# Five GIN layers with edge features over a 3125-node graph

A Trainium2 kernel in raw Bass, and a series of changes to it. Each change is traced through the code, then its result is given.

The first block walks 175 strips of 18 destination columns, in which edge counts gather in PSUM and are evacuated into `adj`, 25 source tiles by 3150 columns, while GpSimd adds the diagonal with `add_own`. Meanwhile ScalarE normalises `x_st` and writes the fp16 high pieces of the features to `hp`, and GpSimd and VectorE subtract to get the low pieces. The last tile has only 53 rows, so slot 0 of that tile keeps its high piece at partitions 0–52 and its low piece at 64–116 (`half_of`), and the sync engine copies the matching `adj` rows to `UPPER`, chunk by chunk. TensorE starts the first layer's aggregation in the same strip loop, from strip 74, and a later block runs the layers. Semaphores such as `s_ev`, `s_own`, `s_copy`, `s_hi` and `hp_done` order the engines, and a branch on `general` recounts edges by another path.

## The inputs

The reference program's inputs, by name, type and shape:

~~~text
x: float32 [3125, 128]
src: int32 [103125]
dst: int32 [103125]
edge_attr_16: float32 [103125, 16]
L0_gnn_W1: float32 [5, 256, 256]
L0_gnn_B1: float32 [5, 256]
L0_gnn_BNW: float32 [5, 256]
L0_gnn_BNB: float32 [5, 256]
L0_gnn_W2: float32 [5, 128, 256]
L0_gnn_B2: float32 [5, 128]
L0_gnn_EW: float32 [5, 128, 16]
L0_gnn_EB: float32 [5, 128]
~~~

## The kernel

This version passes the check below. Parts that the changes do not touch are left out, as marked.

~~~python
import concourse.bass as bass
from concourse import mybir
from contextlib import ExitStack
P = 128
N_NODES, D = 3125, 128
N_EDGES, EDGE_F = 103125, 16
HID = 2 * D
LAYERS = 5
EPS = 1e-5
NODE_TILES = -(-N_NODES // P)
LAST_ROWS = N_NODES - (NODE_TILES - 1) * P
REC = 1 + EDGE_F
EXACT = 256
GW = 6
SG = 3
SC = SG * GW
COLS = 25 * 7 * SC
STRIPS = COLS // SC
GROUPS = COLS // GW
CHUNKS = 7
CW = COLS // CHUNKS
CSTRIPS = CW // SC
T = 2
WIN = T * P
STEP = 8
AW = NODE_TILES * GW
SLOTS = 2
CNT_BANKS = 3
FIRSTS = -(-N_EDGES // WIN) - 1
LIN = (FIRSTS + 1) * WIN
PAIRS = LIN + WIN
FAR = 1 << 20
GB = 106
BLOCKS = -(-GROUPS // GB)
ROW_TILES = 33
RUN = 11
TILES = ROW_TILES * NODE_TILES
STEPS = -(-(-(-N_EDGES // P)) // RUN)
DW = 40
LEAD = 2
ATTR_PARTS = ((0, 2), (2, 6), (6, 12), (12, 18), (18, 25))
SELF_TILE = TILES
BATCH = 5
PAD_TILES = TILES + NODE_TILES
BATCHES = PAD_TILES // BATCH
UNITS = -(-NODE_TILES // 4)
UW = 4 * P
TERMS = 6
SK = TERMS * REC
PIECES = 2
UPPER = 64
LN_SCALE = 1024.0
TOP = 2.0 ** 14
ALU = mybir.AluOpType
ACT = mybir.ActivationFunctionType
F32, BF16, FP16, I32 = mybir.dt.float32, mybir.dt.bfloat16, mybir.dt.float16, mybir.dt.int32
AX = mybir.AxisListType
W1A, W2T, B1, BNW, BNB, B2 = 0, 256, 512, 514, 516, 518
WP_COLS = 646
W1B, EWB = 0, 256
MP_COLS = 256 + SK
PLUS1, S_A, S_B, M_A, M_B, EPSC, ZERO, STACK = 0, 1, 2, 3, 4, 5, 6, 8
C_COLS = STACK + SK
ds = bass.ds
STAGE, DST_AT, TAB_AT, X_AT, ATTR_AT = 616, 1640, 1706, 1772, 2028
COUNT_AT, KEYS_AT, KEYS_OUT_AT = 0, 8, 9
MOMENTS_AT, SD_AT, SHIFT_AT, NORM_AT = 18, 24, 26, 27
AGG0_AT, AGG0_SPAN = 74, 100
class Steps:
    def __init__(self, engine, sem, base=0):
        self.engine, self.sem, self.base, self.n = engine, sem, base, 0
    def then(self, ins):
        self.n += 1
        ins.then_inc(self.sem, 1)
        self.engine.wait_ge(self.sem, self.base + self.n)
def window_of(i, q):
    return P * (i // 3) + 43 * (i % 3) + 4 * q - 17
def last_step(c):
    return max(i for i in range(STEPS) if window_of(i, 0) < (c + 1) * CW)
def step_strip(i):
    return max(i - LEAD, 0)
# ... lines 82 to 90 left out
def agg0_steps(u):
    n = CHUNKS * NODE_TILES - NODE_TILES
    return [(j // NODE_TILES, j % NODE_TILES) for j in range(n) if AGG0_AT + j * AGG0_SPAN // n == u]
def gin_program(nc, x, first, dst_lin, pair_lin, src, dst, attr, consts, wpack, mpack, out, rest_dram):
    assert COLS % CHUNKS == 0 and CW % SC == 0 and CHUNKS % 2 == 1 and UNITS % 2 == 1
    assert SG * AW <= 512 and PAD_TILES % BATCH == 0 and TILES * P >= N_EDGES and STEPS * RUN <= TILES
    with ExitStack() as whole:
        def sem(name):
            return whole.enter_context(nc.semaphore(name))
        def sb(ctx, name, shape, dt):
            return ctx.enter_context(nc.sbuf_tensor(name, shape, dt))
        banks = [whole.enter_context(nc.psum_tensor(f"bank{i}", [P, 512], F32)) for i in range(8)]
# ... lines 103 to 113 left out
        flag = sb(whole, "flag", [1, 1], I32)
        def half_of(s):
            return hp[UPPER * s:UPPER * s + LAST_ROWS, NODE_TILES - 1, 0, :]
        def pieces_of(k):
            return range(PIECES if k < NODE_TILES - 1 else 1)
        def units(view, u):
            return view[:, 4 * u:min(4 * u + 4, NODE_TILES)]
        def rest_view(c):
            return h1[:, 0, :].bitcast(BF16)[:, ds(c * (2 * CW), CW)]
# ... lines 123 to 126 left out
        with ExitStack() as ctx:
# ... lines 128 to 143 left out
            def carver():
                cut = [0]
                def carve(n, dt=BF16):
                    a = cut[0]
                    cut[0] += n if dt == BF16 else 2 * n
                    assert cut[0] <= 2 * (COLS - MP_COLS)
                    v = h1_words[:, a:cut[0]]
                    return v if dt == BF16 else v.bitcast(dt)
                return carve
# ... lines 153 to 166 left out
            def row_st(b):
                return words[0:GB, 3 * b, s0:s0 + WIN]
            def hi_st(b):
                return words[0:GB, 3 * b, s0 + WIN:s0 + 2 * WIN]
            def pair_st(b):
                return words[0:GB, 3 * b + 1, s0:s0 + 2 * WIN]
            def rel_st(b):
                return wordsf[0:GB, 3 * b + 2, s0:s0 + WIN]
            def lo_st(b):
                return adj[0:GB, 3 * b + 2, STAGE + 2 * WIN:STAGE + 3 * WIN]
            def a_st(b):
                return adj[0:GB, 3 * b + 2, STAGE + 3 * WIN:STAGE + 4 * WIN]
            first_i = words[:, 3 * BLOCKS, s0:s0 + FIRSTS]
            def less_st(b):
                return wordsf[0:GB, 3 * BLOCKS + 1 + b, s0:s0 + FIRSTS]
# ... lines 182 to 232 left out
            PIECES_OWN = diag_pieces()
            def out_view(u):
                return adj[:, :, ds(u * SC, SC)].rearrange("p k (g m) -> p g k m", g=SG)
            def bank_view(b):
                return cnt_ps[b][:, 0:SG * AW].rearrange("p (g k m) -> p g k m", g=SG, m=GW)
            def equal(out, values, key, n, j):
                pairs = values[:, 0:n].rearrange("p (c t) -> p c t", t=2)
                return nc.vector.tensor_tensor(out.rearrange("p (j c t) -> p j c t", j=j, t=2),
                                               pairs.unsqueeze(1).to_broadcast([P, j, n // 2, 2]),
                                               key.unsqueeze(2).to_broadcast([P, j, n // 2, 2]), ALU.is_equal)
            def agg0_products(k, c, bank, stop):
                for s in pieces_of(k):
                    last = nc.tensor.matmul(bank[:, 0:CW], hp[:, k, s, :], adj[:, k, ds(c * CW, CW)],
                                            start=(k == 0 and s == 0), stop=stop and s == pieces_of(k)[-1])
                return last
            def stack(w):
                return nc.tensor.matmul(stack_ps[0:SK, 0:w], cst[0:REC, STACK:STACK + SK], sums[:, 0:w],
                                        start=True, stop=True, skip_group_check=True)
            def take_off(diag, w):
                return nc.tensor.matmul(stack_ps[0:SK, 0:w], diag[:, :], piece[:, 0:w], start=False, stop=True,
                                        skip_group_check=True)
            def stacked_out(out, w):
                return nc.scalar.activation(out, stack_ps[0:SK, 0:w], ACT.Identity, bias=cst[0:SK, PLUS1:PLUS1 + 1])
            with nc.Block() as block:
                @block.sync
                def _(sp):
                    sp.dma_start(first_i, first.partition_broadcast(P)).then_inc(s_first, 16)
                    sp.dma_start(cst[:, :], consts).then_inc(l_c, 16)
                    def attr_rows(m):
                        a, b = ATTR_PARTS[m]
                        sp.dma_start(attr_i[:, a:b, :],
                                     attr[:, a * ROW_TILES * REC:b * ROW_TILES * REC].rearrange(
                                         "p (k x) -> p k x", k=b - a)).then_inc(s_attr[m], 16)
                    sp.wait_ge(s_row[0], 16)
                    sp.dma_start(dst_st, dst[:, 0:TILES].rearrange("p (k t) -> p k t", k=NODE_TILES)).then_inc(s_dst, 16)
                    attr_rows(0)
                    sp.wait_ge(s_pair[0], 16)
                    for m in range(1, len(ATTR_PARTS)):
                        attr_rows(m)
                    sp.dma_start(wp[:, :], wpack[0]).then_inc(l_wp, 16)
                    sp.dma_start(mp, mpack[0]).then_inc(l_mp, 16)
                    for c in range(CHUNKS):
                        sp.wait_ge(s_own, sum(b <= (c + 1) * CW for _, _, b in PIECES_OWN))
                        sp.wait_ge(s_ev, (c + 1) * CSTRIPS)
                        if c >= 1:
                            sp.wait_ge(s_copy, 16 * c)
                        sp.dma_start(adj[UPPER:UPPER + LAST_ROWS, NODE_TILES - 1, c * CW:(c + 1) * CW],
                                     adj[0:LAST_ROWS, NODE_TILES - 1, c * CW:(c + 1) * CW]).then_inc(s_copy, 16)
                    sp.wait_ge(s_copy, 16 * CHUNKS)
                @block.gpsimd
                def _(pool):
                    nc.gpsimd.iota(thr[:, :], [[GW * GB, BLOCKS]], base=0, channel_multiplier=GW,
                                   allow_small_or_imprecise_dtypes=True).then_inc(s_thr, 1)
                    nc.gpsimd.memset(x_st[:, NODE_TILES - 1, :], 0.0).then_inc(s_zero, 1)
                    nc.gpsimd.memset(ident[:, :], 0.0).then_inc(s_ident0, 1)
                    nc.gpsimd.memset(ones[:, :], 1.0)
                    nc.gpsimd.iota(iota_a[:, :].rearrange("p (k m) -> p k m", m=GW), [[STEP, NODE_TILES], [1, GW]], base=0,
                                   channel_multiplier=0, allow_small_or_imprecise_dtypes=True)
                    nc.gpsimd.iota(iota_lo[:, :], [[1, P]], base=0, channel_multiplier=0,
                                   allow_small_or_imprecise_dtypes=True)
                    nc.gpsimd.iota(iota_d, [[1, DW]], base=0, channel_multiplier=0,
                                   allow_small_or_imprecise_dtypes=True).then_inc(s_iota, 1)
                    pool.wait_ge(s_ident0, 1)
                    nc.gpsimd.affine_select(out=ident[:, :], in_=ident[:, :], compare_op=ALU.not_equal, fill=1.0,
                                            base=0, pattern=[[-1, P]], channel_multiplier=1).then_inc(s_ident, 1)
                    def rows(b):
                        pool.wait_ge(s_lidx, 1 if b == 0 else 2)
                        nc.gpsimd.indirect_dma_start(row_st(b), None, dst_lin.rearrange("(r w) -> r w", w=WIN),
                                                     bass.IndirectOffsetOnAxis(row_i[0:GB, b:b + 1], 0)
                                                     ).then_inc(s_row[b], 16)
                    def pairs(b):
                        pool.wait_ge(s_start, b + 1)
                        nc.gpsimd.indirect_dma_start(pair_st(b), None, pair_lin,
                                                     bass.IndirectOffsetOnAxis(start_i[0:GB, b:b + 1], 0)
                                                     ).then_inc(s_pair[b], 16)
                    def low_piece(i):
                        pool.wait_ge(s_hi, i + 1)
                        nc.gpsimd.tensor_tensor(units(hp, i)[:, :, 1, :], units(x_st, i), units(hp, i)[:, :, 0, :],
                                                ALU.subtract).then_inc(hp_done, 1)
                    def add_own(n):
                        k, a, b = PIECES_OWN[n]
                        pool.wait_ge(s_ev, -(-b // SC))
                        nc.gpsimd.tensor_tensor(adj[:, k, a:b], adj[:, k, a:b], ident[:, a - k * P:b - k * P],
                                                ALU.add).then_inc(s_own, 1)
                    rows(0)
                    nc.gpsimd.iota(tab.rearrange("p k (r q) -> p k r q", r=3), [[P, NODE_TILES], [43, 3], [4, RUN]],
                                   base=-17, channel_multiplier=0,
                                   allow_small_or_imprecise_dtypes=True).then_inc(s_tab, 1)
                    pairs(0)
                    for b in range(1, BLOCKS):
                        rows(b)
                    for b in range(1, BLOCKS):
                        pairs(b)
                    n = 0
                    for u in range(STRIPS):
                        if u >= NORM_AT + 4 and (u - NORM_AT) % 4 == 0 and (u - NORM_AT) // 4 < UNITS:
                            low_piece((u - NORM_AT) // 4 - 1)
                        while n < len(PIECES_OWN) and PIECES_OWN[n][2] <= (u + 1) * SC:
                            add_own(n)
                            n += 1
                    assert n == len(PIECES_OWN)
                    pool.wait_ge(s_own, len(PIECES_OWN))
                @block.vector
                def _(dve):
                    V = nc.vector
                    steps = Steps(dve, s_chain)
                    def dst_one_hots(i):
                        if i >= SLOTS:
                            dve.wait_ge(s_step, i - 1)
                        k, t = i // 3, (i % 3) * RUN
                        V.tensor_tensor(dst_oh[:, i % SLOTS, :].rearrange("p (q w) -> p q w", q=RUN),
                                        iota_d.unsqueeze(1).to_broadcast([P, RUN, DW]),
                                        rel_d[:, k, t:t + RUN].unsqueeze(2).to_broadcast([P, RUN, DW]),
                                        ALU.is_equal).then_inc(s_doh, 1)
                    def starts(b):
                        dve.wait_ge(s_row[b], 16)
                        steps.then(V.tensor_scalar(rel_st(b), row_st(b), thr[0:GB, b:b + 1], None, ALU.is_lt, ALU.add,
                                                   accum_out=count2[0:GB, b:b + 1]))
                        V.scalar_tensor_tensor(start_i[0:GB, b:b + 1], count1[0:GB, b:b + 1], float(WIN),
                                               count2[0:GB, b:b + 1], ALU.mult, ALU.add).then_inc(s_start, 1)
                    def keys(b):
                        dve.wait_ge(s_pair[b], 16)
                        pair = pair_st(b).rearrange("p (e c) -> p e c", c=2)
                        V.tensor_scalar(hi_st(b), pair[:, :, 0], 7, 3, ALU.logical_shift_right, ALU.logical_shift_left)
                        steps.then(V.tensor_scalar(rel_st(b), pair[:, :, 1], thr[0:GB, b:b + 1], -1.0, ALU.subtract, ALU.max))
                        V.scalar_tensor_tensor(lo_st(b), hi_st(b), -float(P // STEP), pair[:, :, 0], ALU.mult,
                                               ALU.add).then_inc(s_key, 1)
                        V.scalar_tensor_tensor(a_st(b), rel_st(b), float(GW), hi_st(b), ALU.min, ALU.add).then_inc(s_key, 1)
# ... lines 361 to 388 left out
                    for u in range(STRIPS):
# ... lines 390 to 399 left out
                            if u == COUNT_AT + 2 * b:
                                starts(b)
                            if u == KEYS_AT + 2 * b:
                                keys(b)
                        if MOMENTS_AT <= u < MOMENTS_AT + 5:
                            for k in range(5 * (u - MOMENTS_AT), 5 * (u - MOMENTS_AT) + 5):
                                last = V.bn_aggr(ln_mv[:, k, :], ln_stats[:, k, :])
                            if u == MOMENTS_AT + 4:
                                last.then_inc(s_mv, 1)
                        if u == NORM_AT + 4 * UNITS + 1:
                            dve.wait_ge(s_hi, UNITS)
                            V.tensor_tensor(half_of(1), x_st[0:LAST_ROWS, NODE_TILES - 1, :], half_of(0),
                                            ALU.subtract).then_inc(hp_done, 1)
                        if u == SHIFT_AT:
                            dve.wait_ge(s_sd, 1)
                            steps.then(V.reciprocal(ln_inv, ln_sd))
                            steps.then(V.tensor_scalar(ln_rstd, ln_inv, LN_SCALE, None, ALU.mult))
                            V.scalar_tensor_tensor(ln_shift, ln_mv[:, :, 0], -1.0, ln_rstd, ALU.mult, ALU.mult
                                                   ).then_inc(s_sh, 1)
                    dve.wait_ge(s_ev, STRIPS)
                    V.tensor_reduce(totp[:, :], tot[:, :], AX.X, ALU.add).then_inc(s_tot, 1)
                    dve.wait_ge(s_s6, CHUNKS)
                    V.tensor_reduce(deg_stat[:, 0:1], s6[0:1, :], AX.X, ALU.add)
                    steps.then(V.tensor_reduce(deg_stat[:, 1:2], s6[0:1, :], AX.X, ALU.max))
                    V.tensor_scalar(deg_stat[:, 2:3], deg_stat[:, 0:1], float(N_EDGES + COLS), None, ALU.not_equal)
                    steps.then(V.tensor_scalar(deg_stat[:, 3:4], deg_stat[:, 1:2], float(EXACT), None, ALU.is_ge))
                    dve.wait_ge(s_all, 1)
# ... lines 427 to 431 left out
                def _(pe):
# ... lines 433 to 485 left out
                    for u in range(STRIPS):
# ... lines 487 to 502 left out
                            if u == step_strip(last_step(c)) + 6:
                                pe.wait_ge(s_pc, 2 * c + 2)
                                take_off(diag_b, CW).then_inc(s_stk, 1)
                        for c, k in agg0_steps(u):
                            if k == 0:
                                pe.wait_ge(s_own, sum(b <= (c + 1) * CW for _, _, b in PIECES_OWN))
                                pe.wait_ge(hp_done, UNITS)
                                if c >= 2:
                                    pe.wait_ge(s_agg0_ev, c - 1)
                            if k == NODE_TILES - 1:
                                pe.wait_ge(s_copy, 16 * (c + 1))
                            last = agg0_products(k, c, agg0_ps[c % 2], k == NODE_TILES - 1)
                            if k == NODE_TILES - 1:
                                last.then_inc(s_agg0, 1)
                    c = CHUNKS - 1
                    pe.wait_ge(s_own, len(PIECES_OWN))
                    pe.wait_ge(s_agg0_ev, c - 1)
                    for k in range(NODE_TILES):
                        if k == NODE_TILES - 1:
                            pe.wait_ge(s_copy, 16 * CHUNKS)
                        last = agg0_products(k, c, agg0_ps[c % 2], k == NODE_TILES - 1)
                        if k == NODE_TILES // 2:
# ... lines 525 to 529 left out
                def _(act):
                    def keys_out(b):
                        act.wait_ge(s_tr, b + 1)
                        for n, out in enumerate((key_lo, key_a)):
                            src_ps = agg0_ps[b % 2][:, n * T * GB:(n + 1) * T * GB].rearrange("p (j g) -> p g j", j=T)
                            nc.scalar.activation(out[:, b * GB:(b + 1) * GB], src_ps.unsqueeze(3).to_broadcast([P, GB, T, 2]),
                                                 ACT.Copy).then_inc(s_kout, 1)
                    def normalise(k):
                        nc.scalar.activation(x_st[:, k, :], x_st[:, k, :], ACT.Relu, bias=ln_shift[:, k:k + 1],
                                             scale=ln_rstd[:, k:k + 1]).then_inc(s_y, 1)
                    def high_piece(i):
                        act.wait_ge(s_y, min(4 * i + 4, NODE_TILES))
                        nc.scalar.activation(units(hp, i)[:, :, 0, :], units(x_st, i), ACT.Copy).then_inc(s_hi, 1)
                    def chunk_out(c):
                        act.wait_ge(s_agg0, c + 1)
                        nc.scalar.activation(agg0[:, c * CW:(c + 1) * CW], agg0_ps[c % 2][:, 0:CW],
                                             ACT.Copy).then_inc(s_agg0_ev, 1)
# ... lines 547 to 621 left out
            s_gload = sem("general_rest_loaded")
            s_gcopy = sem("general_last_tile_copied")
            s_gfree = sem("general_rest_buffer_free")
            s_gagg = sem("general_chunk")
            s_gagg_ev = sem("general_chunk_out")
            GCHAIN = 3
            with nc.If(general > 0):
                with nc.Block() as block:
                    @block.sync
                    def _(sp):
                        def load(t):
                            sp.dma_start(g_src, src[:, ds(t * BATCH, BATCH)]).then_inc(s_gw, 16)
                            sp.dma_start(g_d, dst[:, ds(t * BATCH, BATCH)]).then_inc(s_gw, 16)
                            sp.dma_start(g_attr, attr[:, ds(t * (BATCH * REC), BATCH * REC)]).then_inc(s_gw, 16)
                        with sp.Fori(0, STRIPS) as u:
                            load(0)
                            with sp.Fori(1, BATCHES) as t:
                                sp.wait_ge(s_gcnt, u * BATCHES + t)
                                load(t)
                            sp.wait_ge(s_grest, u + 1)
                            sp.dma_start(rest_dram.rearrange("p (k c) -> p k c", k=NODE_TILES)[:, :, ds(u * SC, SC)],
                                         rest.rearrange("p (k m) -> p k m", k=NODE_TILES)).then_inc(s_gst, 16)
                        sp.wait_ge(s_gst, 16 * STRIPS)
                        sp.wait_ge(s_gev, STRIPS)
                        last_rest = rest_dram[:, (NODE_TILES - 1) * COLS:NODE_TILES * COLS]
                        sp.dma_start(last_rest[UPPER:UPPER + LAST_ROWS, :], last_rest[0:LAST_ROWS, :]).then_inc(s_gcopy, 16)
                        sp.wait_ge(s_gcopy, 16)
                        sp.dma_start(adj[UPPER:UPPER + LAST_ROWS, NODE_TILES - 1, :],
                                     adj[0:LAST_ROWS, NODE_TILES - 1, :]).then_inc(s_gcopy, 16)
                        sp.wait_ge(s_gcopy, 32)
                        with sp.Fori(0, CHUNKS) as c:
                            with sp.Fori(0, NODE_TILES) as k:
                                sp.wait_ge(s_gfree, c * NODE_TILES + k + 1)
                                sp.dma_start(rest_view(0), rest_dram[:, ds(k * COLS + c * CW, CW)]).then_inc(s_gload, 16)
                    @block.gpsimd
                    def _(pool):
                        nc.gpsimd.iota(g_first, [[GW, SG]], base=0, channel_multiplier=0,
                                       allow_small_or_imprecise_dtypes=True)
                        nc.gpsimd.iota(g_iota, [[1, SC]], base=0, channel_multiplier=0,
                                       allow_small_or_imprecise_dtypes=True).then_inc(s_gset, 1)
                    @block.vector
                    def _(dve):
                        V = nc.vector
                        dve.wait_ge(s_gset, 1)
                        with dve.Fori(0, STRIPS) as u:
                            with dve.Fori(0, BATCHES) as t:
                                steps = Steps(dve, s_gch, (u * BATCHES + t) * GCHAIN)
                                dve.wait_ge(s_gw, (u * BATCHES + t + 1) * 48)
                                three = [P, SG, BATCH]
                                V.tensor_scalar(g_hi, g_src, 7, 3, ALU.logical_shift_right, ALU.logical_shift_left)
                                steps.then(V.tensor_tensor(g_rel, g_d.unsqueeze(1).to_broadcast(three),
                                                           g_first.unsqueeze(2).to_broadcast(three), ALU.subtract))
                                V.scalar_tensor_tensor(g_klo, g_hi.unsqueeze(2).to_broadcast([P, BATCH, 2]), -float(P // STEP),
                                                       g_src.unsqueeze(2).to_broadcast([P, BATCH, 2]), ALU.mult, ALU.add)
                                steps.then(V.tensor_scalar(g_clip, g_rel, -1.0, float(GW), ALU.max, ALU.min))
# ... lines 677 to 688 left out
                            V.tensor_scalar(g_first, g_first, float(SC), None, ALU.add).then_inc(s_gnext, 1)
                            dve.wait_ge(s_gev, u + 1)
                            for g in range(SG):
                                last = V.tensor_tensor(
# ... lines 693 to 698 left out
                    def _(pe):
                        def batch(u, t, first_batch):
                            pe.wait_ge(s_goh, u * BATCHES + t + 1)
                            for g in range(SG):
                                for j in range(BATCH):
                                    n = g * BATCH + j
                                    nc.tensor.matmul(cnt_ps[0][:, g * AW:(g + 1) * AW], g_lo[:, j * P:(j + 1) * P],
                                                     g_a[:, n * AW:(n + 1) * AW], start=(first_batch and n == 0),
                                                     stop=(j == BATCH - 1), skip_group_check=True)
                            for j in range(BATCH):
                                last = nc.tensor.matmul(att_ps[0][0:REC, 0:SC], g_attr[:, j * REC:(j + 1) * REC],
                                                        g_dst[:, j * SC:(j + 1) * SC], start=(first_batch and j == 0),
                                                        stop=(j == BATCH - 1), skip_group_check=True)
                            last.then_inc(s_gcnt, 1)
                        with pe.Fori(0, STRIPS) as u:
                            batch(u, 0, True)
                            with pe.Fori(1, BATCHES) as t:
                                batch(u, t, False)
                            pe.wait_ge(s_gev, u + 1)
                            stack(SC).then_inc(s_gstack, 1)
                            pe.wait_ge(s_gpc, 2 * u + 1)
                            take_off(diag_a, SC).then_inc(s_gstack, 1)
                            pe.wait_ge(s_gpc, 2 * u + 2)
                            take_off(diag_b, SC).then_inc(s_gstack, 1)
                            pe.wait_ge(s_grest, u + 1)
                            pe.wait_ge(s_gs6, u + 1)
                        pe.wait_ge(s_gcopy, 32)
                        pe.sem_inc(s_gfree, 1)
                        with pe.Fori(0, CHUNKS) as c:
                            for k in range(NODE_TILES):
                                agg0_products(k, c, agg0_ps[0], False)
                            for k in range(NODE_TILES):
                                pe.wait_ge(s_gload, (c * NODE_TILES + k + 1) * 16)
                                for s in pieces_of(k):
                                    last = nc.tensor.matmul(agg0_ps[0][:, 0:CW], hp[:, k, s, :], rest_view(0), start=False,
                                                            stop=(k == NODE_TILES - 1))
                                last.then_inc(s_gfree, 1)
# ... lines 736 to 739 left out
                    def _(act):
                        with act.Fori(0, STRIPS) as u:
                            act.wait_ge(s_gcnt, (u + 1) * BATCHES)
                            nc.scalar.activation(out_view(u), bank_view(0), ACT.Copy)
                            nc.scalar.activation(sums[:, 0:SC], att_ps[0][0:REC, 0:SC], ACT.Copy).then_inc(s_gev, 1)
                            act.wait_ge(s_gstack, 3 * u + 1)
                            stacked_out(piece[:, 0:SC], SC).then_inc(s_gpc, 1)
# ... lines 747 to 753 left out
        with ExitStack() as ctx:
# ... lines 755 to 797 left out
            BN_STEPS = 4
            WSTEPS = 16
            def tiles_of(u):
                return 1 if u == UNITS - 1 else 4
            def rows_of(u):
                return LAST_ROWS if u == UNITS - 1 else P
            def unit_view(half, u):
                k, r = tiles_of(u), rows_of(u)
                if u == UNITS - 1:
                    return aggT[0:r, half * D:(half + 1) * D].rearrange("p (k f) -> p k f", k=k)
                return h1[0:r, half, u * UW:u * UW + k * P].rearrange("p (k f) -> p k f", k=k)
            def w2_view(u):
                k, r = tiles_of(u), rows_of(u)
                return w2_ps[u % 2][0:r, 0:k * P].rearrange("p (k f) -> p k f", k=k)
            def hp_view(u, piece):
                k, r = tiles_of(u), rows_of(u)
                return hp[0:r, u * 4:u * 4 + k, piece, :]
            def later(l):
                return not (isinstance(l, int) and l == 0)
            with nc.Block() as block:
                @block.sync
                def _(sp):
                    def load_layer(l):
                        sp.wait_ge(hp_done, (l + 1) * UNITS)
                        sp.dma_start(mp, mpack[ds(l, 1)].rearrange("a p c -> (a p) c")).then_inc(l_mp, 16)
                        sp.dma_start(wp[:, :], wpack[ds(l, 1)].rearrange("a p c -> (a p) c")).then_inc(l_wp, 16)
# ... lines 824 to 836 left out
                    for u in range(UNITS):
                        sp.wait_ge(o_done, u + 1)
                        if u < UNITS - 1:
                            sp.dma_start(out[u * UW:(u + 1) * UW, :].rearrange("(k p) f -> p k f", p=P),
                                         unit_view(1, u)).then_inc(o_st, 16)
                        else:
                            sp.dma_start(out[u * UW:N_NODES, :], aggT[0:LAST_ROWS, D:2 * D]).then_inc(o_st, 16)
                    sp.wait_ge(o_st, 16 * UNITS)
                @block.tensor
                def _(pe):
                    def aggregate(l, c, b):
                        n = (l - 1) * CHUNKS + c
                        if not (isinstance(c, int) and c < 2):
                            pe.wait_ge(agg_ev, n - 1)
                        def products(k, stop):
                            for s in pieces_of(k):
                                last = nc.tensor.matmul(agg_ps[b][:, 0:CW], hp[:, k, s, :], adj[:, k, ds(c * CW, CW)],
                                                        start=(k == 0 and s == 0), stop=stop and s == pieces_of(k)[-1])
                            return last
                        for k in range(NODE_TILES - 1):
                            if isinstance(c, int) and c == 0 and k % 4 == 0:
                                pe.wait_ge(hp_done, l * UNITS + k // 4 + 1)
                            products(k, False)
                        if isinstance(c, int) and c == 0:
                            pe.wait_ge(hp_done, (l + 1) * UNITS)
                        with pe.If(general > 0):
                            for k in range(NODE_TILES):
                                pe.wait_ge(rest_loaded, (n * NODE_TILES + k + 1) * 16)
                                for s in pieces_of(k):
                                    last = nc.tensor.matmul(agg_ps[b][:, 0:CW], hp[:, k, s, :], rest_view(c),
                                                            start=False, stop=False)
                                last.then_inc(rest_free, 1)
                            products(NODE_TILES - 1, True).then_inc(agg_done, 1)
                        with pe.Else():
                            products(NODE_TILES - 1, True).then_inc(agg_done, 1)
                    def hidden(l, c, b):
                        if isinstance(c, int) and c == 0:
                            pe.wait_ge(m_done, l + 1)
                            pe.wait_ge(w1_scaled, l + 1)
                        if not (isinstance(c, int) and c < 2):
                            pe.wait_ge(h1_ev, l * CHUNKS + c - 1)
                        for h in range(2):
                            nc.tensor.matmul(w1_ps[b][h][:, 0:CW], m6[:, h * P:(h + 1) * P], s6[:, ds(c * CW, CW)],
                                             start=True, stop=False)
                        if later(l):
                            pe.wait_ge(agg_ev, (l - 1) * CHUNKS + c + 1)
                        sums_in = aggT[:, 0:CW] if later(l) else agg0[:, c * CW:(c + 1) * CW]
                        for h in range(2):
                            nc.tensor.matmul(w1_ps[b][h][:, 0:CW], wp[:, W1A + h * P:W1A + (h + 1) * P], sums_in,
                                             start=False, stop=True).then_inc(w1_done, 1)
                    def edge_weights(l):
                        pe.wait_ge(l_mp, (l + 1) * 16)
                        nc.tensor.matmul(w2_ps[0][0:SK, 0:HID], mp[:, EWB:EWB + SK], mp[:, W1B:W1B + HID],
                                         start=True, stop=True).then_inc(m_ps, 1)
                    def bounds(l):
                        pe.wait_ge(uw_done, l + 1)
                        for h in range(2):
                            last = nc.tensor.matmul(w2_ps[1][:, 0:D], ones[:, :], uw[:, h * P:(h + 1) * P],
                                                    start=(h == 0), stop=(h == 1))
                        last.then_inc(bound, 1)
                    def project(l, u, final):
                        if u == 0 and not final:
                            pe.wait_ge(w2_scaled, l + 1)
                        pe.wait_ge(relu_done, l * UNITS + u + 1)
                        if u == 0:
                            pe.wait_ge(relu0_done, l + 1)
                        if u >= 2:
                            pe.wait_ge(t_done, l * UNITS + u - 1)
                        r = rows_of(u)
                        for j in range(tiles_of(u)):
# ... lines 907 to 941 left out
                def _(act):
                    def evac_agg(l, c, b):
                        n = (l - 1) * CHUNKS + c
                        act.wait_ge(agg_done, n + 1)
                        if not (isinstance(c, int) and c == 0):
                            act.wait_ge(w1_done, (l * CHUNKS + c) * 2)
                        nc.scalar.activation(aggT[:, 0:CW], agg_ps[b][:, 0:CW], ACT.Copy).then_inc(agg_ev, 1)
# ... lines 949 to 957 left out
                    def relu(l, u):
                        for h in range(1 if u == 0 else 2):
                            v = h1[:, h, u * UW:min((u + 1) * UW, COLS)]
                            last = nc.scalar.activation(v, v, ACT.Relu, bias=shift[:, h:h + 1], scale=scale[:, h:h + 1])
                        last.then_inc(relu_done, 1)
                    def normalise(l, final):
# ... lines 964 to 966 left out
                        for u in range(UNITS + 2):
                            if u < UNITS:
                                relu(l, u)
                            if u >= 2 and not final:
                                act.wait_ge(t_done, l * UNITS + u - 1)
                                nc.scalar.activation(hp_view(u - 2, 0), unit_view(0, u - 2), ACT.Relu).then_inc(hi_done, 1)
                    def layer(l, final):
                        act.wait_ge(l_wp, (l + 1) * 16)
# ... lines 975 to 989 left out
                def _(pool):
                    nc.gpsimd.memset(ones[:, :], 1.0).then_inc(ones_done, 1)
                @block.vector
                def _(dve):
                    V = nc.vector
                    def absolute(out, v):
                        return V.scalar_tensor_tensor(out, v, -1.0, v, ALU.mult, ALU.max)
                    def weights(l, final):
# ... lines 998 to 1018 left out
                        steps.then(absolute(parts, w2))
                        V.tensor_tensor(parts, parts, ub.unsqueeze(2).to_broadcast([P, 2, D]), ALU.mult).then_inc(uw_done, 1)
                        return steps
                    def scale_of_bound(l, steps):
# ... lines 1023 to 1030 left out
                    def scale_weights(l, steps):
                        b2 = wp[:, B2:B2 + D]
                        w2 = wp[:, W2T:W2T + HID].rearrange("p (h f) -> p h f", h=2)
                        steps.then(V.tensor_scalar(row[:, 0, :], row[:, 3, :], TOP, None, ALU.mult))
                        steps.then(V.tensor_tensor(b2, b2, row[:, 0, :], ALU.mult))
                        steps.then(V.tensor_tensor(w2, w2, row[:, 0:1, :].to_broadcast([P, 2, D]), ALU.mult))
                    def scale_back(l, steps):
                        steps.then(V.tensor_scalar(row[:, 3, :], row[:, 2, :], 1.0 / TOP, None, ALU.mult))
                        steps.then(V.tensor_tensor(row[:, 1, :], row[:, 3, :], ident[:, :], ALU.mult))
                        V.tensor_reduce(inv[:, 0:1], row[:, 1, :], AX.X, ALU.add).then_inc(w2_scaled, 1)
                    def statistics(l, c, b, last=False):
                        cols = N_NODES - (CHUNKS - 1) * CW if last else CW
                        for h in range(2):
                            dve.wait_ge(w1_done, (l * CHUNKS + c) * 2 + h + 1)
                            V.bn_stats(stats[:, h, ds(c * 6, 6)], w1_ps[b][h][:, 0:cols]
                                       ).then_inc(st_last if last and h == 1 else st_done, 1)
                    def bn(l):
                        statistics(l, CHUNKS - 1, 0, True)
# ... lines 1049 to 1058 left out
                        steps.then(V.tensor_tensor(ms, mean_b, scale, ALU.mult))
                        V.tensor_tensor(shift, wp[:, BNB:BNB + 2], ms, ALU.subtract).then_inc(bn_ready, 1)
                        v = h1[:, 1, 0:UW]
                        dve.wait_ge(h1_ev, (l + 1) * CHUNKS)
                        dve.wait_ge(bn_ready, l + 1)
                        steps.then(V.tensor_scalar(v, v, scale[:, 1:2], shift[:, 1:2], ALU.mult, ALU.add))
                        V.tensor_scalar(v, v, 0.0, None, ALU.max).then_inc(relu0_done, 1)
                        assert steps.n == BN_STEPS
                    def add_bias(l, u):
                        k, r = tiles_of(u), rows_of(u)
                        dve.wait_ge(w2_done, l * UNITS + u + 1)
                        V.tensor_tensor(unit_view(0, u), w2_view(u),
                                        wp[0:r, B2:B2 + D].unsqueeze(1).to_broadcast([r, k, D]), ALU.add).then_inc(t_done, 1)
                    def low_piece(l, u):
                        dve.wait_ge(hi_done, l * UNITS + u + 1)
                        low = hp_view(u, 1) if u < UNITS - 1 else half_of(1).unsqueeze(1)
                        V.scalar_tensor_tensor(low, unit_view(0, u), 0.0, hp_view(u, 0), ALU.max,
                                               ALU.subtract).then_inc(hp_done, 1)
                    def residual(l, u):
                        k, r = tiles_of(u), rows_of(u)
                        dve.wait_ge(t_done, l * UNITS + u + 1)
                        V.tensor_tensor(unit_view(1, u), unit_view(0, u), x_res[0:r, 4 * u:4 * u + k, :],
                                        ALU.add).then_inc(o_done, 1)
                    def layer(l, final):
                        steps = weights(l, final)
                        parts = {1: scale_of_bound, 2: scale_weights, 3: scale_back}
                        for c in range(CHUNKS - 1):
                            statistics(l, c, c % 2)
                            if c in parts and not final:
                                parts[c](l, steps)
                        assert final or steps.n == WSTEPS
                        bn(l)
                        if final:
                            dve.wait_ge(l_x, 32)
                        for u in range(UNITS + 1):
                            if u < UNITS:
                                add_bias(l, u)
                            if u >= 1:
                                residual(l, u - 1) if final else low_piece(l, u - 1)
                    layer(0, False)
                    with dve.Fori(1, LAYERS - 1) as l:
                        layer(l, False)
                    layer(LAYERS - 1, True)
def kernel(x, src, dst, edge_attr_16, L0_gnn_W1, L0_gnn_B1, L0_gnn_BNW, L0_gnn_BNB, L0_gnn_W2, L0_gnn_B2,
# ... lines 1103 to 1106 left out
    def by_tile(a, fill, own=None):
        a = np.asarray(a)
        pad = np.full((PAD_TILES * P,) + a.shape[1:], fill, a.dtype)
        pad[:N_EDGES] = a
        if own is not None:
            pad[SELF_TILE * P:SELF_TILE * P + N_NODES] = own
        return np.ascontiguousarray(np.moveaxis(pad.reshape((PAD_TILES, P) + a.shape[1:]), 1, 0))
# ... lines 1114 to 1151 left out
    ins = [nc.dram_tensor(n, a.shape, mybir.dt.from_np(a.dtype), kind="ExternalInput").ap() for n, a in arrays.items()]
    out = nc.dram_tensor("out", (N_NODES, D), F32, kind="ExternalOutput").ap()
    def scratch(name, shape, dt):
        return nc.dram_tensor(name, shape, dt, kind="Internal").ap()
# ... lines 1156 to 1159 left out
~~~

## The check

Each version is built for the chip and then run in the instruction-level simulator with its race detector on. The run must end, and the outputs must be finite and agree with the reference within bounds. A version can fail by a data race (a PSUM bank conflict among them), a semaphore race, a deadlock, NaN or inf, wrong values, a read of memory that it has not written, or a refusal by the build. The simulator fills memory that was never written with NaN and refuses most reads of bytes that still belong to an earlier tile.

## Change 1, to the kernel above

~~~diff
--- before.py
+++ after.py
@@ -274,8 +274,6 @@
                     for c in range(CHUNKS):
                         sp.wait_ge(s_own, sum(b <= (c + 1) * CW for _, _, b in PIECES_OWN))
                         sp.wait_ge(s_ev, (c + 1) * CSTRIPS)
-                        if c >= 1:
-                            sp.wait_ge(s_copy, 16 * c)
                         sp.dma_start(adj[UPPER:UPPER + LAST_ROWS, NODE_TILES - 1, c * CW:(c + 1) * CW],
                                      adj[0:LAST_ROWS, NODE_TILES - 1, c * CW:(c + 1) * CW]).then_inc(s_copy, 16)
                     sp.wait_ge(s_copy, 16 * CHUNKS)
@@ -645,7 +643,6 @@
                         sp.wait_ge(s_gev, STRIPS)
                         last_rest = rest_dram[:, (NODE_TILES - 1) * COLS:NODE_TILES * COLS]
                         sp.dma_start(last_rest[UPPER:UPPER + LAST_ROWS, :], last_rest[0:LAST_ROWS, :]).then_inc(s_gcopy, 16)
-                        sp.wait_ge(s_gcopy, 16)
                         sp.dma_start(adj[UPPER:UPPER + LAST_ROWS, NODE_TILES - 1, :],
                                      adj[0:LAST_ROWS, NODE_TILES - 1, :]).then_inc(s_gcopy, 16)
                         sp.wait_ge(s_gcopy, 32)
~~~

The change removes the sync engine's s_copy wait between the chunk copies within adj, and its s_gcopy wait between the two copies of the general branch. Two things are to be checked: whether s_copy at 16 * (c + 1) means that the copy of chunk c has fully landed, and whether the two s_gcopy transfers are independent, with every reader waiting for 32.

Copy c now waits only for `s_own` and for `s_ev` at 25 * (c + 1). For chunks 1 and 2 neither count depends on an earlier copy, so the copies of chunks 0 and 1 can be in flight together, both adding to `s_copy`. Each moves 53 partitions. By the Trainium skill's page "DMA: Bandwidth & Descriptors", a transfer issued from SP uses the largest k up to 16 that divides the slowest dimension, and the sequencer posts the other 16 - k at once. As 53 is prime, k is 1: each copy adds 15 on issue and 1 when its data lands. Two issued copies give 30.

TensorE's wait for chunk 0, `pe.wait_ge(s_copy, 16 * (c + 1))`, asks for 16. It can pass on increments of later copies while chunk 0 has not landed. The value 16 no longer names one transfer, which is a semaphore race.

The `s_gcopy` pair is independent: one moves rows of `rest_dram`, the other rows of `adj`. Both readers wait for 32, which needs both transfers complete, so that place holds.

Verdict: it fails with a semaphore race.

Result: the version failed with a semaphore race.

~~~text
SemaphoreRace: PE (I-3037) waits for semaphore $151 last_tile_copied >= 16, which can be met by SP (I-66) (incremented it to 16) and also by SP (I-72) (incremented it to 48): on hardware the wait may pass after either.
~~~

## Change 2, to the kernel above

This one passes the check and is taken as given; a later change starts from it.

~~~diff
--- before.py
+++ after.py
@@ -325,7 +325,7 @@
                         pairs(b)
                     n = 0
                     for u in range(STRIPS):
-                        if u >= NORM_AT + 4 and (u - NORM_AT) % 4 == 0 and (u - NORM_AT) // 4 < UNITS:
+                        if u >= NORM_AT + 4 and (u - NORM_AT) % 4 == 0 and (u - NORM_AT) // 4 <= UNITS:
                             low_piece((u - NORM_AT) // 4 - 1)
                         while n < len(PIECES_OWN) and PIECES_OWN[n][2] <= (u + 1) * SC:
                             add_own(n)
@@ -406,10 +406,6 @@
                                 last = V.bn_aggr(ln_mv[:, k, :], ln_stats[:, k, :])
                             if u == MOMENTS_AT + 4:
                                 last.then_inc(s_mv, 1)
-                        if u == NORM_AT + 4 * UNITS + 1:
-                            dve.wait_ge(s_hi, UNITS)
-                            V.tensor_tensor(half_of(1), x_st[0:LAST_ROWS, NODE_TILES - 1, :], half_of(0),
-                                            ALU.subtract).then_inc(hp_done, 1)
                         if u == SHIFT_AT:
                             dve.wait_ge(s_sd, 1)
                             steps.then(V.reciprocal(ln_inv, ln_sd))
~~~

## Change 3, on top of change 2

~~~diff
--- before.py
+++ after.py
@@ -325,7 +325,7 @@
                         pairs(b)
                     n = 0
                     for u in range(STRIPS):
-                        if u >= NORM_AT + 4 and (u - NORM_AT) % 4 == 0 and (u - NORM_AT) // 4 <= UNITS:
+                        if u >= NORM_AT + 4 and (u - NORM_AT) % 4 == 0 and (u - NORM_AT) // 4 < UNITS:
                             low_piece((u - NORM_AT) // 4 - 1)
                         while n < len(PIECES_OWN) and PIECES_OWN[n][2] <= (u + 1) * SC:
                             add_own(n)
~~~

The change returns the GpSimd strip loop's bound to < UNITS, in a version whose Vector block no longer writes half_of(1). Two things are to be checked: whether hp_done reaches UNITS for the tensor engine's wait before agg0_products and for load_layer, and whether half_of(1) holds the last tile's low piece when agg0_products reads it.

With `< UNITS` the loop calls `low_piece` at strips 31, 35, 39, 43, 47 and 51, for units 0 to 5. At strip 55 the quotient is 7 and the test fails. The version it starts from has no Vector increment in this block, so `hp_done` stops at 6.

At strip 74 TensorE reaches chunk 0, k = 0, and `pe.wait_ge(hp_done, UNITS)` asks for 7. The only other increments come from the Vector `low_piece(l, u)` in the layers' block. That call waits for `hi_done`, whose ScalarE step waits for `t_done`, whose `add_bias` waits for `w2_done` from TensorE's layer work. TensorE reaches that work only after this block, so the seventh increment stands behind the wait that needs it. `load_layer(l)` asks for (l + 1) * 7 and stands behind it too.

In this block `half_of(1)` is filled only by `high_piece(6)`, which copies the zero padding rows, so it holds no low piece. `agg0_products` never gets to read it: the kernel deadlocks.

Verdict: it deadlocks.

Result: the version deadlocked.

~~~text
DeadlockException: Deadlock detected!
simulate(): machine quiescent with 40 timeline(s) still parked — deadlock:
  core 0 I-185: parked on SemWait { wait: SyncWait { sync_type: semaphore, id: 137, ant_name: Some("strip_evacuated"), wait_mode: sem_ge_imm, wait_value: Some(79), wait_reg: None }, receive_overhead_ns: 35 }
  core 0 I-187: parked on DeviceAcquire { device: Engine { engine: Pool, component: WAIT_STAGE }, role: OTHER, parts: DeviceParts { mask: 65535, mode: 0 } }
  core 0 I-189: parked on DeviceAcquire { device: Engine { engine: Pool, component: WAIT_STAGE }, role: OTHER, parts: DeviceParts { mask: 65535, mode: 0 } }
  core 0 I-191: parked on DeviceAcquire { device: Engine { engine: Pool, component: WAIT_STAGE }, role: OTHER, parts: DeviceParts { mask: 65535, mode: 0 } }
[cut]
~~~

## Change 4, to the kernel above

~~~diff
--- before.py
+++ after.py
@@ -509,8 +509,6 @@
                                 pe.wait_ge(hp_done, UNITS)
                                 if c >= 2:
                                     pe.wait_ge(s_agg0_ev, c - 1)
-                            if k == NODE_TILES - 1:
-                                pe.wait_ge(s_copy, 16 * (c + 1))
                             last = agg0_products(k, c, agg0_ps[c % 2], k == NODE_TILES - 1)
                             if k == NODE_TILES - 1:
                                 last.then_inc(s_agg0, 1)
~~~

The change removes the tensor engine's s_copy wait before the last node tile's products in the strip loop, keeping the one for the final chunk. Two things are to be checked: whether rows UPPER onward of chunk c in adj hold the copied counts when agg0_products reads them, and whether the waits left on s_own, hp_done and s_agg0_ev order that read against the sync engine's transfer.

`agg0_products` reads `adj[:, k, ds(c * CW, CW)]` on all 128 partitions. For k = 24 that includes partitions 64–116, which the sync engine's transfer for chunk c writes from rows 0–52. Its completion is told only by `s_copy`, 16 per chunk. Chunk 0 reaches k = 24 at strip 74 + 24 * 100 // 150 = 90, where no line now waits for that semaphore. Rows `UPPER` onward may or may not hold the copied counts when they are read.

The waits left are all at k = 0. `s_own` is the same count that the sync engine itself awaits before issuing the transfer, so it releases reader and writer alike. `hp_done` counts subtractions into `hp`. `s_agg0_ev` counts ScalarE evacuations of the product banks and is awaited only from c = 2. None of these waits needs the copy to have landed.

The remaining wait for 16 * `CHUNKS` stands behind the strip loop, after chunks 0 to 5 have been read. The first read of tile 24, in chunk 0, races with the transfer into `adj`.

Verdict: it fails with a data race.

Result: the version failed with a data race.

~~~text
RaceCondition: Single-core race (core 0)
READ(adj) without proper synchronization with prior op WRITE(adj) that updates last_tile_copied to 16, but this READ only waited on last_tile_copied >= 0. The prior op is SDMA packets on HWDGE queue of SP (qSPDynamicHW) engines 0 (#10 on engine 0).
Prior Instruction I-66 :  SP DMACopy wait:S[strip_evacuated]>=25 out=[dt.bfloat16@adj_set+5115600:[[78750, 53], [1, 450]]] in=[dt.bfloat16@adj_set+75600:[[78750, 53], [1, 450]]] queue=qSPDynamicHW mode=Copy oob_is_err=True cce_op=AluOpType.bypass single_packet=False ant_dge_precooked=False  update:S[last_tile_copied]+=16
[cut]
~~~
